# A change to a kernel

A Trainium2 kernel in raw Bass. Each change is traced through the code before it is run; then its result is given, and at the end why.

## The inputs

From the reference program:

~~~python
kernel_name = 'mk_pixart_seq_d4_seqx_r8_f0dda6'
~~~

The reference program's inputs, by name, type and shape:

~~~text
x: float32 [8, 256, 128]
cond_1024: float32 [8, 128]
ctx_768: float32 [8, 64, 96]
L0_xcond_n1_w: float32 [128, 256]
L0_xcond_n1_b: float32 [256]
L0_xcond_n2_w: float32 [128, 256]
L0_xcond_n2_b: float32 [256]
L0_xcond_n3_w: float32 [128, 256]
L0_xcond_n3_b: float32 [256]
L0_xcond_q1: float32 [128, 1024]
L0_xcond_k1: float32 [128, 1024]
L0_xcond_v1: float32 [128, 1024]
L0_xcond_o1_w: float32 [1024, 128]
L0_xcond_o1_b: float32 [128]
L0_xcond_q2: float32 [128, 1024]
L0_xcond_k2: float32 [96, 1024]
L0_xcond_v2: float32 [96, 1024]
L0_xcond_o2_w: float32 [1024, 128]
L0_xcond_o2_b: float32 [128]
L0_xcond_ff_w1: float32 [128, 1024]
L0_xcond_ff_b1: float32 [1024]
L0_xcond_ff_w2: float32 [512, 128]
L0_xcond_ff_b2: float32 [128]
L1_xcond_W_ada: float32 [128, 768]
L1_xcond_b_ada: float32 [768]
L1_xcond_W_qkv: float32 [128, 384]
L1_xcond_b_qkv: float32 [384]
L1_xcond_W_proj: float32 [128, 128]
L1_xcond_b_proj: float32 [128]
L1_xcond_W_ctx: float32 [96, 128]
L1_xcond_b_ctx: float32 [128]
L1_xcond_W_q: float32 [128, 128]
L1_xcond_W_k: float32 [128, 128]
L1_xcond_W_v: float32 [128, 128]
L1_xcond_W_out: float32 [128, 128]
L1_xcond_b_out: float32 [128]
L1_xcond_W_fc1: float32 [128, 512]
L1_xcond_b_fc1: float32 [512]
L1_xcond_W_fc2: float32 [512, 128]
L1_xcond_b_fc2: float32 [128]
L2_xcond_ln1_w: float32 [128]
L2_xcond_ln1_b: float32 [128]
L2_xcond_g1_w: float32 [128, 128]
L2_xcond_g1_b: float32 [128]
L2_xcond_b1_w: float32 [128, 128]
L2_xcond_b1_b: float32 [128]
L2_xcond_ln2_w: float32 [128]
L2_xcond_ln2_b: float32 [128]
L2_xcond_g2_w: float32 [128, 128]
L2_xcond_g2_b: float32 [128]
L2_xcond_b2_w: float32 [128, 128]
L2_xcond_b2_b: float32 [128]
L2_xcond_sa_wq: float32 [128, 1024]
L2_xcond_sa_wkv: float32 [128, 2048]
L2_xcond_sa_wo: float32 [1024, 128]
L2_xcond_sa_bo: float32 [128]
L2_xcond_ca_lnc_w: float32 [96]
L2_xcond_ca_lnc_b: float32 [96]
L2_xcond_ca_wq: float32 [128, 1024]
L2_xcond_ca_wkv: float32 [96, 2048]
L2_xcond_ca_wo: float32 [1024, 128]
L2_xcond_ca_bo: float32 [128]
L2_xcond_ff_w1: float32 [128, 512]
L2_xcond_ff_b1: float32 [512]
L2_xcond_ff_w2: float32 [512, 128]
L2_xcond_ff_b2: float32 [128]
L3_xcond_ln1_w: float32 [128]
L3_xcond_ln1_b: float32 [128]
L3_xcond_ln2_w: float32 [128]
L3_xcond_ln2_b: float32 [128]
L3_xcond_ln3_w: float32 [128]
L3_xcond_ln3_b: float32 [128]
L3_xcond_Wqkv: float32 [128, 384]
L3_xcond_bqkv: float32 [384]
L3_xcond_Wos: float32 [128, 128]
L3_xcond_bos: float32 [128]
L3_xcond_Wq: float32 [128, 128]
L3_xcond_bq: float32 [128]
L3_xcond_Wk: float32 [96, 128]
L3_xcond_bk: float32 [128]
L3_xcond_Wv: float32 [96, 128]
L3_xcond_bv: float32 [128]
L3_xcond_Woc: float32 [128, 128]
L3_xcond_boc: float32 [128]
L3_xcond_W1: float32 [128, 512]
L3_xcond_b1: float32 [512]
L3_xcond_W2: float32 [512, 128]
L3_xcond_b2: float32 [128]
L3_xcond_Wmod: float32 [128, 768]
L3_xcond_bmod: float32 [768]
~~~

## The kernel

This version passes the check below. Parts that the changes do not touch are left out, as marked.

~~~python
import concourse.bass as bass
from concourse import mybir
from contextlib import ExitStack
import numpy as np
F32 = mybir.dt.float32
ACT = mybir.ActivationFunctionType
ALU = mybir.AluOpType
AXX = mybir.AxisListType.X
NB, N, D = 8, 256, 128
J, CD = 64, 96
H = 16
P = 128
NT = N // P
STREAMS = 2
NORMS = 11
WEIGHTS = [
    [("q1", 1, 1024), ("k1", 1, 1024), ("v1", 1, 1024), ("o1_w", 8, 128), ("q2", 1, 1024), ("k2", 1, 1024),
     ("v2", 1, 1024), ("o2_w", 8, 128), ("ff_w1", 1, 1024), ("ff_w2", 4, 128)],
    [("W_qkv", 1, 384), ("W_proj", 1, 128), ("W_ctx", 1, 128), ("W_q", 1, 128), ("W_k", 1, 128), ("W_v", 1, 128),
     ("W_out", 1, 128), ("W_fc1", 1, 512), ("W_fc2", 4, 128)],
    [("sa_wq", 1, 1024), ("sa_wkv", 1, 2048), ("sa_wo", 8, 128), ("ca_wq", 1, 1024), ("ca_wkv", 1, 2048),
     ("ca_wo", 8, 128), ("ff_w1", 1, 512), ("ff_w2", 4, 128)],
# ... lines 23 to 25 left out
MODS = (
# ... lines 27 to 31 left out
MOD_BIAS = (
# ... lines 33 to 37 left out
VECS = [(0, "ff_b1", 8), (1, "b_qkv", 3), (1, "b_ctx", 1), (1, "b_fc1", 4), (2, "ca_lnc_w", 1), (2, "ca_lnc_b", 1),
        (2, "ff_b1", 4), (3, "bqkv", 3), (3, "bq", 1), (3, "bk", 1), (3, "bv", 1), (3, "b1", 4)]
OUT_BIAS = [(0, "o1_b"), (0, "o2_b"), (0, "ff_b2"), (1, "b_proj"), (1, "b_out"), (1, "b_fc2"),
            (2, "sa_bo"), (2, "ca_bo"), (2, "ff_b2"), (3, "bos"), (3, "boc"), (3, "b2")]
BLOCKS = [
    dict(kind="self", layer=0, norm=0, hd=64, q=("q1", 0), k=("k1", 0), v=("v1", 0), o="o1_w"),
    dict(kind="cross", layer=0, norm=1, hd=64, q=("q2", 0), k=("k2", 0), v=("v2", 0), o="o2_w"),
    dict(kind="ff", layer=0, norm=2, w1="ff_w1", b1="ff_b1", w2="ff_w2", act="glu"),
    dict(kind="self", layer=1, norm=3, hd=8, q=("W_qkv", 0), k=("W_qkv", 128), v=("W_qkv", 256), o="W_proj",
         bq=("b_qkv", 0), bk=("b_qkv", 1), bv=("b_qkv", 2)),
    dict(kind="cross", layer=1, norm=4, hd=8, q=("W_q", 0), k=("W_k", 0), v=("W_v", 0), o="W_out", project=True),
    dict(kind="ff", layer=1, norm=5, w1="W_fc1", b1="b_fc1", w2="W_fc2", act="tanh"),
    dict(kind="self", layer=2, norm=6, hd=64, q=("sa_wq", 0), k=("sa_wkv", 0), v=("sa_wkv", 1024), o="sa_wo",
         rope=True),
    dict(kind="cross", layer=2, norm=6, hd=64, q=("ca_wq", 0), k=("ca_wkv", 0), v=("ca_wkv", 1024), o="ca_wo",
         rope=True, normed=True),
    dict(kind="ff", layer=2, norm=7, w1="ff_w1", b1="ff_b1", w2="ff_w2", act="erf"),
    dict(kind="self", layer=3, norm=8, hd=8, q=("Wqkv", 0), k=("Wqkv", 128), v=("Wqkv", 256), o="Wos",
         bq=("bqkv", 0), bk=("bqkv", 1), bv=("bqkv", 2)),
    dict(kind="cross", layer=3, norm=9, hd=8, q=("Wq", 0), k=("Wk", 0), v=("Wv", 0), o="Woc",
         bq=("bq", 0), bk=("bk", 0), bv=("bv", 0)),
    dict(kind="ff", layer=3, norm=10, w1="W1", b1="b1", w2="W2", act="erf"),
]
EPS = [1e-5, 1e-6, 1e-5, 1e-5]
LENGTH = [{("self", 64): 60, ("self", 8): 52, ("cross", 64): 32, ("cross", 8): 32, ("ff", 0): 12}[
    b["kind"], b.get("hd", 0)] for b in BLOCKS]
START = [sum(LENGTH[:k]) for k in range(len(BLOCKS) + 1)]
BATCH_TIME = START.pop()
AHEAD = 1
STEP = {64: 5, 8: 4}
ORDER8 = [(4 * (2 * (p % 2)) + p // 2, 4 * (2 * (p % 2) + 1) + p // 2) for p in range(8)]
CONSTS = dict(ident=128, mask16=16, mask64=2, mask_rope=2, cos_q=N, sin_q=N, cos_k=N, sin_k=N)
def columns(sizes):
    at, out = 0, {}
    for name, n in sizes:
        out[name] = (at, at + n)
        at += n
    return out, at
WCOLS = [columns([(n, c * w) for n, c, w in ws]) for ws in WEIGHTS]
CCOLS = columns(CONSTS.items())
VCOLS = columns([("mod_bias", 2 * NORMS), ("ln_w", NORMS), ("ln_b", NORMS), ("cond", NB)]
                + [((la, n), c) for la, n, c in VECS])
class Signal:
    def __init__(self, sem, counts):
        self.sem, self.counts, self.n = sem, counts, 0
    def mark(self, *label):
        self.n += 1
        assert self.counts.setdefault(label, self.n) == self.n, label
        return self.sem, 1
    def at(self, *label):
        return self.sem, self.counts.get(label, 1)
def in_turn(*programs):
    times = [next(g) for g in programs]
    while min(times) < float("inf"):
        s = times.index(min(times))
        following = next(programs[s], float("inf"))
        assert following >= times[s], "a stream's steps must come in the order of their times"
        times[s] = following
def program(nc, t, counts):
    ctx = ExitStack()
    with ctx:
        def sb(name, shape):
            return ctx.enter_context(nc.sbuf_tensor(name, shape, F32))
# ... lines 101 to 103 left out
        weights = [sb(f"weights{la}", [P, WCOLS[la][1]]) for la in range(4)]
        mod_all = sb("mod_all", [P, NB, 2 * NORMS])
        silu = sb("silu", [P, 4, NB])
        minus_half = sb("minus_half", [P, 2])
        def const(name):
            a, b = CCOLS[0][name]
            return consts[:, a:b]
        def vec(key, i=0, n=1):
            a = VCOLS[0][key][0] + i
            return vecs[:, a:a + n]
        def w(layer, name, rows=P):
            a, b = WCOLS[layer][0][name]
            return weights[layer][0:rows, a:b]
# ... lines 117 to 120 left out
        S = []
        for s in range(STREAMS):
            b = Stream()
            b.x = sb(f"x{s}", [P, NT, D])
            b.y = sb(f"y{s}", [P, NT, D])
            b.xb = sb(f"x_plus_bias{s}", [P, NT, D])
            b.xn = sb(f"x_normed{s}", [P, NT, D])
            b.hT = sb(f"hT{s}", [P, N])
            b.mod = sb(f"mod{s}", [P, 2 * NORMS])
# ... lines 130 to 148 left out
            b.bank = {n: ctx.enter_context(nc.psum_tensor(f"psum_{n}{s}", [P, 512], F32)) for n in ("A", "B", "T", "O")}
            S.append(b)
        def sem(name):
            x = ctx.enter_context(nc.semaphore(name))
            return x
# ... lines 154 to 156 left out
        pre_act, pre_dve, pre_pe = sem("pre_act"), sem("pre_dve"), sem("pre_pe")
        names = ("x_loaded", "ctx_loaded", "stored", "tensor_done", "scalar_done", "vector_done", "gpsimd_done")
        phase_sems = {(n, s): sem(f"{n}{s}") for s in range(STREAMS) for n in names}
        def begin(phase):
            for s, b in enumerate(S):
                b.x_loaded, b.ctx_loaded, b.stored = (phase_sems[n, s] for n in names[:3])
                b.pe, b.act, b.dve, b.pool = (
                    Signal(phase_sems[n, s], counts.setdefault((phase, n, s), {})) for n in names[3:])
        def end():
            numbers = sorted(x.num for x in phase_sems.values())
            assert numbers[-1] - numbers[0] + 1 == len(numbers)
            nc.vector.sem_clear(range(numbers[0], numbers[-1] + 1))
            nc.all_engine_barrier()
        mod_w = S[0].kk[:, 0:2 * NORMS * D]
        with nc.Block() as block:
            @block.sync
            def _(sp):
                sp.dma_start(vecs[:, :], t["vecs"]).then_inc(mods_loaded, 16)
                sp.dma_start(mod_w, t["mod_w"]).then_inc(mods_loaded, 16)
                sp.dma_start(consts[:, :], t["consts"]).then_inc(consts_loaded, 16)
                sp.dma_start(out_bias[:, :, :].rearrange("p k d -> p (k d)"),
                             t["out_bias"].partition_broadcast(P)).then_inc(consts_loaded, 16)
                for la in range(4):
                    sp.dma_start(weights[la][:, :], t[f"weights{la}"]).then_inc(weights_loaded[la], 16)
                sp.wait_ge(consts_loaded, 32)
                sp.wait_ge(mods_loaded, 32)
            @block.scalar
            def _(act):
                act.wait_ge(mods_loaded, 32)
                nc.scalar.activation(silu[:, 0, :], vec("cond", 0, NB), ACT.Exp, scale=-1.0).then_inc(pre_act, 1)
            @block.tensor
            def _(pe):
                ps = S[0].bank["A"]
                pe.wait_ge(mods_loaded, 32)
                pe.wait_ge(pre_dve, 4)
                for j, (la, _, _) in enumerate(MODS):
                    rhs = silu[:, 3, :] if la in (1, 3) else vec("cond", 0, NB)
                    last = nc.tensor.matmul(ps[:, j * NB:(j + 1) * NB], mod_w[:, j * D:(j + 1) * D], rhs,
                                            start=True, stop=True)
                last.then_inc(pre_pe, 1)
            @block.vector
            def _(dve):
                nc.vector.memset(minus_half[:, :], -0.5).then_inc(pre_dve, 1)
                dve.wait_ge(pre_act, 1)
                nc.vector.tensor_scalar(silu[:, 1, :], silu[:, 0, :], 1.0, None, ALU.add).then_inc(pre_dve, 1)
                dve.wait_ge(pre_dve, 2)
                nc.vector.reciprocal(silu[:, 2, :], silu[:, 1, :]).then_inc(pre_dve, 1)
                dve.wait_ge(pre_dve, 3)
                dve.wait_ge(mods_loaded, 32)
                nc.vector.tensor_tensor(silu[:, 3, :], silu[:, 2, :], vec("cond", 0, NB), ALU.mult).then_inc(pre_dve, 1)
                dve.wait_ge(pre_pe, 1)
                m = mod_all[:, :, :].rearrange("p b j -> p j b")
                nc.vector.tensor_tensor(m, S[0].bank["A"][:, 0:2 * NORMS * NB].rearrange("p (j b) -> p j b", b=NB),
                                        vec("mod_bias", 0, 2 * NORMS).unsqueeze(2).broadcast_to([P, 2 * NORMS, NB]),
                                        ALU.add).then_inc(pre_dve, 1)
                sc = mod_all[:, :, 0:2 * NORMS:2]
                sh = mod_all[:, :, 1:2 * NORMS:2]
                tmp = S[0].p[:, 0, 0:NB * NORMS].rearrange("p (b m) -> p b m", b=NB)
                dve.wait_ge(pre_dve, 5)
                nc.vector.tensor_scalar(tmp, sc, 1.0, None, ALU.add).then_inc(pre_dve, 1)
                dve.wait_ge(pre_dve, 6)
                nc.vector.tensor_tensor(sc, tmp, vec("ln_w", 0, NORMS).unsqueeze(1).broadcast_to([P, NB, NORMS]),
                                        ALU.mult).then_inc(pre_dve, 1)
                tmp2 = S[0].p[:, 1, 0:NB * NORMS].rearrange("p (b m) -> p b m", b=NB)
                nc.vector.tensor_tensor(tmp2, tmp, vec("ln_b", 0, NORMS).unsqueeze(1).broadcast_to([P, NB, NORMS]),
                                        ALU.mult).then_inc(pre_dve, 1)
                dve.wait_ge(pre_dve, 8)
                nc.vector.tensor_tensor(sh, sh, tmp2, ALU.add).then_inc(pre_dve, 1)
        last_k = len(BLOCKS) - 1
        def tensor_program(s, pe, plan):
            b = S[s]
            reader = {}
            def claim(name, sig, *label):
                if name in reader:
                    pe.wait_ge(*reader[name])
                reader[name] = sig.at(*label)
                return b.bank[name]
            def mm(out, lhsT, rhs, start=True, stop=True):
                return nc.tensor.matmul(out, lhsT, rhs, start=start, stop=stop)
            def tr(out, in_, n=P):
                return nc.tensor.transpose(out, in_, ident[0:n, 0:n])
            def mm_swapped(out, lhsT, rhs):
                mm(out[0:64, :], lhsT[:, 64:P], rhs)
                return mm(out[64:P, :], lhsT[:, 0:64], rhs)
            for n, (k, t0) in enumerate(plan):
                blk = BLOCKS[k]
                kind, la = blk["kind"], blk["layer"]
                yield t0 + 2
                T = claim("T", b.act, k, "hT")
                for ti in range(NT):
                    pe.wait_ge(*b.dve.at(k, "xn", ti))
                    last = tr(T[:, ti * P:(ti + 1) * P], b.xn[:, ti, :])
                last.then_inc(*b.pe.mark(k, "xnT"))
                pe.wait_ge(weights_loaded[la], 16)
                ctxT = b.ctxT
                if kind == "cross":
                    if k == 1 and s == 0:
                        pe.wait_ge(b.ctx_loaded, 32)
                    if blk.get("normed"):
                        yield t0 + 2.5
                        O = claim("O", b.act, k, "ctx_nT")
                        pe.wait_ge(*b.dve.at(k, "ctx_n"))
                        tr(O[0:CD, 0:J], b.ctx_n[:, :], J).then_inc(*b.pe.mark(k, "ctxT"))
                        ctxT = b.ctx_nT[0:CD, :]
                    if blk.get("project"):
                        yield t0 + 2.5
                        O = claim("O", b.act, k, "ctx_nT")
                        mm(O[:, 0:2 * J], w(la, "W_ctx", CD), b.ctxT[:, :]).then_inc(*b.pe.mark(k, "ctxT"))
                        ctxT = b.ctx_nT
                rows = P if blk.get("project") else CD
                if kind in ("self", "cross"):
                    wq = w(la, blk["q"][0])[:, blk["q"][1]:]
                    hd, rope = blk["hd"], blk.get("rope")
                    q_maker = b.pool if rope else b.act if hd == 64 else b.dve
                    if kind == "cross":
                        yield t0 + 2.8
                        wk = w(la, blk["k"][0], rows)[:, blk["k"][1]:]
                        wv = w(la, blk["v"][0], rows)[:, blk["v"][1]:]
                        if k == 7 or k == 4:
                            pe.wait_ge(*b.act.at(k, "ctx_nT"))
                        if hd == 64:
                            A = claim("A", b.dve, k, "k_cos" if rope else "k")
# ... lines 279 to 281 left out
                            if rope:
                                B = claim("B", b.dve, k, "k_sin")
# ... lines 284 to 286 left out
                            for half in range(2):
                                B = claim("BA"[half], b.act, k, "v", half)
                                mm(B[:, :], ctxT[:, :], wv[:, half * 512:(half + 1) * 512])\
                                    .then_inc(*b.pe.mark(k, "v", half))
                        else:
                            A = claim("A", b.act, k, "k_plain")
                            mm(A[:, 0:J], wk[:, 0:P], ctxT[:, 0:J]).then_inc(*b.pe.mark(k, "k"))
                            B = claim("B", b.dve, k, "v")
# ... lines 295 to 297 left out
                    if hd == 64:
                        for g in range(4):
# ... lines 300 to 302 left out
                            for r, name in enumerate(names):
                                A = claim(name, *((b.dve, k, ("q_cos", "q_sin")[r], g) if rope else (b.act, k, "q", g)))
# ... lines 305 to 309 left out
                            if kind == "self":
                                wk = w(la, blk["k"][0])[:, blk["k"][1]:]
                                names = ("T", "O") if rope else ("BO"[g % 2],)
                                for r, name in enumerate(names):
                                    A = claim(name, b.dve, k, *((("k_cos", "k_sin")[r], g) if rope else ("k", g)))
# ... lines 315 to 319 left out
                    else:
                        A = claim("A", b.dve, k, "q", 0)
                        mm(A[:, 0:N], wq[:, 0:P], b.hT[:, :]).then_inc(*b.pe.mark(k, "q", 0))
                        if kind == "self":
                            wk = w(la, blk["k"][0])[:, blk["k"][1]:]
                            A = claim("B", b.act, k, "k_plain")
                            mm(A[:, 0:N], wk[:, 0:P], b.hT[:, :]).then_inc(*b.pe.mark(k, "k", 0))
                    if kind == "self":
                        wv = w(la, blk["v"][0])[:, blk["v"][1]:]
                        if hd == 64:
                            for ti in range(NT):
                                yield t0 + 9 + ti
                                for half in range(2):
                                    A = claim(("AT", "BO")[half][ti], b.act, k, "v", ti, half)
                                    mm(A[:, :], b.hT[:, ti * P:(ti + 1) * P], wv[:, half * 512:(half + 1) * 512])\
                                        .then_inc(*b.pe.mark(k, "v", ti, half))
                        else:
                            A = claim("T", b.dve, k, "v")
# ... lines 338 to 340 left out
                if kind == "self":
                    t1 = t0 + 12
                    for p in range(8 + 1):
                        if p < 8:
# ... lines 345 to 352 left out
                            for ti in range(NT):
                                A = claim("AB"[ti], b.act, k, "exp", p, ti)
                                qc = b.qT[:, p if hd == 64 else 0, ti * P:(ti + 1) * P]
                                mm(A[:, :], qc, b.kk[:, p * 512:(p + 1) * 512]).then_inc(*b.pe.mark(k, "scores", p, ti))
                        if p > 0:
                            r = p - 1
                            if hd == 8 and p == 8:
                                yield t1 + STEP[hd] * p + 0.6
                                T = claim("T", b.act, k, "R")
                                pe.wait_ge(*b.dve.at(k, "spread"))
                                for ti in range(NT):
                                    last = tr(T[:, ti * P:(ti + 1) * P], b.xn[:, ti, :])
                                last.then_inc(*b.pe.mark(k, "R"))
                            for h2 in range(2):
                                yield t1 + STEP[hd] * p + 1 + h2
                                T = claim("T", (b.act, b.dve)[h2], k, "pT", r, h2)
# ... lines 369 to 378 left out
                            if hd == 64 or r == 0:
                                O = claim("O", *((b.act, k, "attn", r) if hd == 64 else (b.dve, k, "attn_n")))
# ... lines 381 to 389 left out
                            for kt in range(NT):
                                for h2 in range(2):
# ... lines 392 to 396 left out
                                    else:
                                        h = ORDER8[r][h2]
                                        q0 = 32 * (h // 4)
                                        last = mm(O[q0:q0 + 32, 0:N], b.v[:, kt * 512 + h * 32:kt * 512 + h * 32 + 32],
                                                  rhs, kt == 0 and r < 2, kt == NT - 1 and r >= 6)
                            last.then_inc(*b.pe.mark(k, "PV", r))
                if kind == "cross":
                    t1 = t0 + 10
                    for half in range(2):
# ... lines 406 to 410 left out
                        for ti in range(NT):
                            A = claim("AB"[ti], *((b.dve, k, "sub", half, ti) if ti == 0 else (b.act, k, "exp", half, ti)))
# ... lines 413 to 419 left out
                    for half in range(2):
                        for i in range(2):
                            yield t1 + 8 + 6 * half + 3 * i
                            T = claim("T", (b.act, b.dve)[i], k, "pT", half, i)
# ... lines 424 to 435 left out
                            if hd == 64 or g == 0:
                                O = claim("O", *((b.act, k, "attn", g) if hd == 64 else (b.dve, k, "attn_n")))
# ... lines 438 to 453 left out
                            if hd == 8 and g == 1:
                                yield t1 + 13.5
                                T = claim("T", b.act, k, "R")
# ... lines 457 to 460 left out
                if kind == "ff":
# ... lines 462 to 465 left out
                    for i, c0 in enumerate(chunks):
                        if i == 2:
                            A = claim("TO"[i - 2], b.dve, k, "hidden", c0 + 1)
                        elif i == 3:
                            A = claim("TO"[i - 2], b.dve, k, "hidden", c0 + 1)
                        else:
                            A = claim("AB"[i], b.act, k, "gelu", c0 % 4 + 1)
# ... lines 473 to 476 left out
                O = claim("O", b.dve, k, "x")
# ... lines 478 to 490 left out
        def scalar_program(s, eng, plan):
            b = S[s]
            def act(out, in_, func=ACT.Identity, **kw):
                return nc.scalar.activation(out, in_, func, **kw)
            for n, (k, t0) in enumerate(plan):
# ... lines 496 to 515 left out
                def bias(name):
                    return vec((la, blk[name][0]), blk[name][1]) if name in blk else 0.0
                if kind == "cross":
# ... lines 519 to 527 left out
                    else:
                        eng.wait_ge(*b.pe.at(k, "k"))
                        act(b.p[:, 0, 0:J], b.bank["A"][:, 0:J], bias=bias("bk")).then_inc(*b.act.mark(k, "k_plain"))
                if kind == "self" and hd == 8:
                    yield t0 + 4.1
                    eng.wait_ge(*b.pe.at(k, "k", 0))
                    act(b.p[:, 0, 0:N], b.bank["B"][:, 0:N], bias=bias("bk")).then_inc(*b.act.mark(k, "k_plain"))
                if kind in ("self", "cross") and hd == 64 and not rope:
                    for g in range(4):
                        yield t0 + 4.1 + 1.2 * g
                        eng.wait_ge(*b.pe.at(k, "q", g))
                        act(b.qT[:, 2 * g:2 * g + 2, :], b.bank["AT"[g % 2]][:, :].rearrange("p (c n) -> p c n", c=2), ACT.Copy, scale=0.125)\
                            .then_inc(*b.act.mark(k, "q", g))
                if kind == "self" and hd == 64:
                    for ti in range(NT):
                        yield t0 + 9.1 + ti
# ... lines 544 to 547 left out
                if kind == "self":
                    t1 = t0 + 12
                    for p in range(8 + 1):
                        if p > 0:
                            r = p - 1
                            if p == 8 and hd == 8:
                                yield t1 + STEP[hd] * p + 0.7
                                eng.wait_ge(*b.pe.at(k, "R"))
# ... lines 556 to 561 left out
                        if p < 8:
# ... lines 563 to 565 left out
                            for ti in range(NT):
# ... lines 567 to 572 left out
                                last.then_inc(*b.act.mark(k, "exp", p, ti))
                        if p > 0 and (hd == 64 or p == 8):
                            yield t1 + STEP[hd] * p + 3.6
                            if hd == 64:
# ... lines 577 to 581 left out
                if kind == "cross":
# ... lines 583 to 594 left out
                    for half in range(2):
                        for i in range(2):
                            g = 2 * half + i
                            if i == 0:
# ... lines 599 to 602 left out
                                act(b.pT[:, i, :], b.bank["T"][:, :], ACT.Copy).then_inc(*b.act.mark(k, "pT", half, i))
                            if hd == 8 and g == 1:
                                yield t1 + 13.6
                                eng.wait_ge(*b.pe.at(k, "R"))
# ... lines 607 to 620 left out
                    func = ACT.Gelu_apprx_tanh if blk["act"] == "tanh" else ACT.Gelu
                    for c in range(4):
                        eng.wait_ge(*b.pe.at(k, "h1", c // 2))
                        out = b.p[:, 0, c * N:(c + 1) * N] if glu else b.qT[:, c, :]
                        act(out, b.bank["AB"[c // 2]][:, (c % 2) * N:(c % 2 + 1) * N], func,
                            bias=vec((la, blk["b1"]), c + (4 if glu else 0))).then_inc(*b.act.mark(k, "gelu", c))
        def vector_program(s, eng, plan, turn):
            b = S[s]
            v = nc.vector
            def spread(ap, n):
                return ap.unsqueeze(2).broadcast_to([ap.shape[0], ap.shape[1], n])
            for n, (k, t0) in enumerate(plan):
                blk = BLOCKS[k]
                kind, la, m = blk["kind"], blk["layer"], blk["norm"]
                hd, rope = blk.get("hd"), blk.get("rope")
                yield t0 + 0.1
                if k == 0:
                    if n:
                        eng.wait_ge(*b.act.at(last_k, "hT"))
                    v.tensor_copy(b.mod[:, :].unsqueeze(1), mod_all[:, bass.ds(turn * STREAMS + s, 1), :])\
                        .then_inc(*b.dve.mark("mod"))
                    eng.wait_ge(b.x_loaded, 16)
                elif n:
                    eng.wait_ge(*b.dve.at(k - 1, "x"))
                if k == 6 and s == 0:
                    eng.wait_ge(b.ctx_loaded, 32)
                for ti in range(NT):
                    v.bn_stats(b.stats[:, ti, :], b.x[:, ti, :]).then_inc(*b.dve.mark(k, "stats", ti))
                for ti in range(NT):
                    eng.wait_ge(*b.dve.at(k, "stats", ti))
                    v.bn_aggr(b.mv[:, ti, :], b.stats[:, ti, :]).then_inc(*b.dve.mark(k, "mv", ti))
                if blk.get("normed"):
                    v.bn_stats(b.cstats[:, :], b.ctx[:, :]).then_inc(*b.dve.mark(k, "cstats"))
                    eng.wait_ge(*b.dve.at(k, "cstats"))
                    v.bn_aggr(b.cmv[:, :], b.cstats[:, :]).then_inc(*b.dve.mark(k, "cmv"))
                yield t0 + 1
                eng.wait_ge(*b.dve.at(k, "mv", 1))
                eng.wait_ge(*b.pool.at(k, "rstd"))
                for ti in range(NT):
                    v.tensor_scalar(b.xn[:, ti, :], b.x[:, ti, :], b.mv[:, ti, 0:1], b.rstd[:, ti:ti + 1],
                                    ALU.subtract, ALU.mult).then_inc(*b.dve.mark(k, "xn", ti))
                if blk.get("normed"):
                    eng.wait_ge(*b.pool.at(k, "crstd"))
                    v.tensor_scalar(b.ctx_n[:, :], b.ctx[:, :], b.cmv[:, 0:1], b.cve[:, 1:2],
                                    ALU.subtract, ALU.mult).then_inc(*b.dve.mark(k, "ctx_n"))
                if kind == "cross" and hd == 64:
                    yield t0 + 2.85
                    kv = b.kk[:, 0:16 * J].rearrange("p (c h n) -> p c h n", c=8, h=2)
                    src = b.bank["A"][:, :].rearrange("p (c n) -> p c n", c=8)
                    if rope:
# ... lines 671 to 681 left out
                        src = t1_.rearrange("p (c n) -> p c n", c=8)
                        eng.wait_ge(*b.pool.at(k, "k_sum"))
                    else:
                        eng.wait_ge(*b.pe.at(k, "k"))
# ... lines 686 to 688 left out
                    last.then_inc(*b.dve.mark(k, "k"))
                if kind == "cross" and hd == 8:
                    yield t0 + 2.95
                    eng.wait_ge(*b.act.at(k, "k_plain"))
# ... lines 693 to 695 left out
                    eng.wait_ge(*b.pe.at(k, "v"))
                    eng.wait_ge(*b.pool.at(k, "v_zero"))
                    bank = b.bank["B"][:, 0:D].rearrange("p (g j d) -> p g j d", g=4, j=4)
                    out = b.v[:, 0:256].rearrange("p (g i c) -> p g i c", g=4, i=2)
# ... lines 700 to 702 left out
                    last.then_inc(*b.dve.mark(k, "v"))
                if kind in ("self", "cross") and hd == 64 and (rope or kind == "self"):
                    for g in range(4):
                        yield t0 + 4.2 + 1.2 * g
                        if rope:
                            cos, sin = table["q"]
                            if g:
                                eng.wait_ge(*b.pool.at(k, "q", g - 1))
                            for r, (tab, bank, name, src) in enumerate(
                                    ((cos, "A", "q_cos", "q"), (sin, "B", "q_sin", "q_swapped"))):
                                eng.wait_ge(*b.pe.at(k, src, g))
# ... lines 714 to 720 left out
                        if rope:
                            cos, sin = table["k"]
                            if g:
                                eng.wait_ge(*b.dve.at(k, "k", g - 1))
                            for r, (tab, bank, name, src) in enumerate(
                                    ((cos, "T", "k_cos", "k"), (sin, "O", "k_sin", "k_swapped"))):
                                eng.wait_ge(*b.pe.at(k, src, g))
                                v.tensor_tensor(b.p[:, 1, r * 512:(r + 1) * 512].rearrange("p (c n) -> p c n", c=2),
                                                b.bank[bank][:, :].rearrange("p (c n) -> p c n", c=2),
                                                tab.unsqueeze(1).broadcast_to([P, 2, N]), ALU.mult)\
                                    .then_inc(*b.dve.mark(k, name, g))
                            eng.wait_ge(*b.pool.at(k, "k_sum", g))
                            src = b.p[:, 1, 0:512].rearrange("p (c n) -> p c n", c=2)
                        else:
# ... lines 735 to 739 left out
                        last.then_inc(*b.dve.mark(k, "k", g))
                if kind in ("self", "cross") and hd == 8:
                    yield t0 + 4.2
                    eng.wait_ge(*b.pe.at(k, "q", 0))
# ... lines 744 to 746 left out
                    if kind == "self":
                        eng.wait_ge(*b.pe.at(k, "v"))
                        eng.wait_ge(*b.pool.at(k, "v_zero"))
                        bank = b.bank["T"][:, 0:N].rearrange("p (t g j d) -> p t g j d", t=2, g=4, j=4)
                        out = b.v[:, 0:1024].rearrange("p (t g j c) -> p t g j c", t=2, g=4, j=4)
# ... lines 752 to 760 left out
                if kind == "self":
                    t1 = t0 + 12
                    for p in range(8 + 1):
                        if p < 8:
                            yield t1 + STEP[hd] * p + 0.2
                            if p == 0 and hd == 8:
                                eng.wait_ge(*b.dve.at(k, "kmask", 7))
                            for ti in range(NT):
                                eng.wait_ge(*b.pe.at(k, "scores", p, ti))
                                c = p * 4 + ti * 2
                                v.tensor_reduce(b.nm[:, c:c + 2], b.bank["AB"[ti]][:, :].rearrange("p (h n) -> p h n", h=2),
                                                AXX, ALU.max, negate=True).then_inc(*b.dve.mark(k, "max", p, ti))
                        if p > 0:
                            r = p - 1
# ... lines 775 to 779 left out
                        if p < 8:
# ... lines 781 to 784 left out
                            if hd == 8:
                                if p == 7:
                                    eng.wait_ge(*b.dve.at(k, "rsum", 7))
                                    rs = b.rs[:, :].rearrange("p (j i t h) -> p j i t h", j=4, i=2, t=NT)
                                    out = b.xn[:, :, :].rearrange("p t (i h j d) -> p t i h j d", i=2, h=2, j=4)
                                    for ti in range(NT):
                                        for i in range(2):
# ... lines 792 to 806 left out
                if kind == "cross":
                    t1 = t0 + 10
                    for half in range(2):
                        for ti in range(NT):
# ... lines 811 to 813 left out
                            bank = b.bank["AB"[ti]][:, :].rearrange("p (h n) -> p h n", h=8)
                            v.tensor_reduce(b.nm[:, c:c + 8], bank, AXX, ALU.max, negate=True)\
                                .then_inc(*b.dve.mark(k, "max", half, ti))
                            if ti:
# ... lines 818 to 838 left out
                    for half in range(2):
                        if hd == 8 and half == 0:
                            yield t1 + 9.5
                            eng.wait_ge(*b.dve.at(k, "rsum", 1, 1))
                            for ti in range(NT):
                                rs = b.rs[:, :].rearrange("p (f t h) -> p f t h", f=2, t=NT)[:, :, ti, :]
                                out = b.xn[:, ti, :].rearrange("p (f h d) -> p f h d", f=2, h=8)
                                last = v.tensor_copy(out, rs.unsqueeze(3).broadcast_to([P, 2, 8, 8]))
                            last.then_inc(*b.dve.mark(k, "spread"))
# ... lines 848 to 852 left out
                    if hd == 8:
# ... lines 854 to 856 left out
                        v.tensor_tensor(b.qT[:, 1, :], b.bank["O"][:, 0:N], b.hT[:, :], ALU.mult)\
                            .then_inc(*b.dve.mark(k, "attn_n"))
                if kind == "ff" and blk["act"] == "glu":
                    yield t0 + 4.2
                    for c in range(4):
# ... lines 862 to 867 left out
                eng.wait_ge(*b.pe.at(k, "out"))
                eng.wait_ge(*b.pool.at(k, "xb"))
                v.tensor_tensor((b.y if k == last_k else b.x)[:, :, :], b.bank["O"][:, 0:NT * D].rearrange("p (t d) -> p t d", t=NT), b.xb[:, :, :],
                                ALU.add).then_inc(*b.dve.mark(k, "x"))
        def gpsimd_program(s, eng, plan):
            b = S[s]
            g_ = nc.gpsimd
            for n, (k, t0) in enumerate(plan):
                blk = BLOCKS[k]
                kind, la = blk["kind"], blk["layer"]
                hd, rope = blk.get("hd"), blk.get("rope")
                yield t0 + 0.5
                eng.wait_ge(*b.dve.at(k, "mv", 1))
                g_.tensor_scalar(b.ve[:, :], b.mv[:, :, 1], EPS[la], None, ALU.add).then_inc(*b.pool.mark(k, "ve"))
                eng.wait_ge(*b.pool.at(k, "ve"))
                g_.tensor_tensor(b.rstd[:, :], b.ve[:, :], minus_half[:, 0:NT], ALU.pow).then_inc(*b.pool.mark(k, "rstd"))
                if blk.get("normed"):
                    eng.wait_ge(*b.dve.at(k, "cmv"))
                    g_.tensor_scalar(b.cve[:, 0:1], b.cmv[:, 1:2], EPS[la], None, ALU.add).then_inc(*b.pool.mark(k, "cve"))
                    eng.wait_ge(*b.pool.at(k, "cve"))
                    g_.tensor_tensor(b.cve[:, 1:2], b.cve[:, 0:1], minus_half[0:J, 0:1], ALU.pow)\
                        .then_inc(*b.pool.mark(k, "crstd"))
                if hd == 8:
                    g_.memset(b.v[:, 0:1024], 0.0).then_inc(*b.pool.mark(k, "v_zero"))
                if kind == "cross" and rope:
                    yield t0 + 2.86
                    eng.wait_ge(*b.dve.at(k, "k_sin"))
                    t1_, t2_ = b.p[:, 1, 0:512], b.p[:, 1, 512:1024]
                    g_.tensor_tensor(t1_, t1_, t2_, ALU.add).then_inc(*b.pool.mark(k, "k_sum"))
                if rope:
                    for g in range(4):
                        yield t0 + 4.3 + 1.2 * g
                        eng.wait_ge(*b.dve.at(k, "q_sin", g))
                        half = b.p[:, 0, :].rearrange("p (r c n) -> p r c n", r=2, c=2)
                        g_.tensor_tensor(b.qT[:, 2 * g:2 * g + 2, :], half[:, 0], half[:, 1], ALU.add)\
                            .then_inc(*b.pool.mark(k, "q", g))
                        if kind == "self":
                            eng.wait_ge(*b.dve.at(k, "k_sin", g))
                            t1_, t2_ = b.p[:, 1, 0:512], b.p[:, 1, 512:1024]
                            g_.tensor_tensor(t1_, t1_, t2_, ALU.add).then_inc(*b.pool.mark(k, "k_sum", g))
                yield t0 + LENGTH[k] - 6
                g_.tensor_tensor(b.xb[:, :, :], b.x[:, :, :],
                                 out_bias[:, k, :].unsqueeze(1).broadcast_to([P, NT, D]), ALU.add)\
                    .then_inc(*b.pool.mark(k, "xb"))
        def load(sp, b, batch):
            at = bass.ds(batch, 1)
            sp.dma_start(b.x[:, :, :], t["x"][at].rearrange("o (t p) d -> p (o t) d", p=P)).then_inc(b.x_loaded, 16)
            sp.dma_start(b.ctx[:, :], t["ctx"][at].rearrange("o j c -> (o j) c")).then_inc(b.ctx_loaded, 16)
            sp.dma_start(b.ctxT[:, :], t["ctxT"][at].rearrange("o c j -> (o c) j")).then_inc(b.ctx_loaded, 16)
        def store(sp, b, batch):
            at = bass.ds(batch, 1)
            sp.wait_ge(*b.dve.at(last_k, "x"))
            sp.dma_start(t["out"][at].rearrange("o (t p) d -> p (o t) d", p=P), b.y[:, :, :]).then_inc(b.stored, 16)
        everything = list(enumerate(START))
        lead = START[AHEAD]
        rest = [(k, time - lead) for k, time in everything[AHEAD:]]
        following = [(k, BATCH_TIME - lead + time) for k, time in everything[:AHEAD]]
        def side_by_side(phase, turn, last):
            begin(phase)
            plans = [everything, rest if last else rest + following]
            with nc.Block() as block:
                @block.sync
                def _(sp):
                    load(sp, S[0], turn * STREAMS)
                    if not last:
                        b = S[1]
                        sp.wait_ge(*b.dve.at(last_k, "xn", 1))
                        sp.wait_ge(*b.pool.at(last_k, "xb"))
                        sp.wait_ge(*b.pe.at(last_k - 1, "v"))
                        load(sp, b, turn * STREAMS + 3)
                    store(sp, S[1], turn * STREAMS + 1)
                    store(sp, S[0], turn * STREAMS)
                    for b in S:
                        sp.wait_ge(b.stored, 16)
                    if not last:
                        sp.wait_ge(S[1].ctx_loaded, 32)
                @block.tensor
                def _(pe):
                    in_turn(*[tensor_program(s, pe, plans[s]) for s in range(STREAMS)])
                @block.scalar
                def _(act):
                    in_turn(*[scalar_program(s, act, plans[s]) for s in range(STREAMS)])
                @block.vector
                def _(dve):
                    in_turn(vector_program(0, dve, plans[0], turn), vector_program(1, dve, plans[1], turn + 1))
                @block.gpsimd
                def _(pool):
                    in_turn(*[gpsimd_program(s, pool, plans[s]) for s in range(STREAMS)])
            end()
        begin("lead")
        with nc.Block() as block:
            @block.sync
            def _(sp):
                load(sp, S[1], 1)
                sp.wait_ge(S[1].ctx_loaded, 32)
            @block.tensor
            def _(pe):
                in_turn(tensor_program(1, pe, everything[:AHEAD]))
            @block.scalar
            def _(act):
                in_turn(scalar_program(1, act, everything[:AHEAD]))
            @block.vector
            def _(dve):
                in_turn(vector_program(1, dve, everything[:AHEAD], 0))
            @block.gpsimd
            def _(pool):
                in_turn(gpsimd_program(1, pool, everything[:AHEAD]))
        end()
        turns = NB // STREAMS
        with nc.Fori(0, turns - 1) as turn:
            side_by_side("loop", turn, False)
        side_by_side("last", turns - 1, True)
def packed(inputs):
    def arr(layer, name):
        return np.asarray(inputs[f"L{layer}_xcond_{name}"])
    def rows(a, chunks):
        out = np.zeros((P, chunks * a.shape[1]), a.dtype)
        if chunks == 1:
            out[:a.shape[0]] = a
        else:
            out[:] = a.reshape(chunks, P, a.shape[1]).transpose(1, 0, 2).reshape(P, -1)
        return out
    rotated = np.arange(1024).reshape(8, 2, 32, 2).transpose(0, 3, 1, 2).reshape(-1)
    order = {"sa_wq": rotated, "ca_wq": rotated}
    order["sa_wkv"] = order["ca_wkv"] = np.concatenate([rotated, np.arange(1024, 2048)])
    t = {}
    for la, ws in enumerate(WEIGHTS):
        t[f"weights{la}"] = np.concatenate(
            [rows(arr(la, n)[:, order[n]] if n in order else arr(la, n), c) for n, c, _ in ws], 1)
    t["mod_w"] = np.concatenate([arr(la, n)[:, c * P:(c + 1) * P] for la, n, c in MODS], 1)
    vec = [arr(la, n)[c * P:(c + 1) * P][:, None] for la, n, c in MOD_BIAS]
    one, zero = np.ones((P, 1), np.float32), np.zeros((P, 1), np.float32)
    vec += [one] * 6 + [arr(2, n)[:, None] for n in ("ln1_w", "ln2_w")] + [arr(3, f"ln{i}_w")[:, None] for i in (1, 2, 3)]
    vec += [zero] * 6 + [arr(2, n)[:, None] for n in ("ln1_b", "ln2_b")] + [arr(3, f"ln{i}_b")[:, None] for i in (1, 2, 3)]
    vec.append(np.asarray(inputs["cond_1024"]).T)
    for la, n, c in VECS:
        a = arr(la, n)
        if a.shape[0] < P:
            a = np.concatenate([a, np.zeros(P - a.shape[0], a.dtype)])
        vec.append(a.reshape(c, P).T)
    t["vecs"] = np.concatenate(vec, 1)
    t["out_bias"] = np.concatenate([arr(la, n) for la, n in OUT_BIAS])
    t["x"] = np.asarray(inputs["x"])
    t["ctx"] = np.asarray(inputs["ctx_768"])
    ctxT = t["ctx"].transpose(0, 2, 1)
    t["ctxT"] = np.concatenate([ctxT, ctxT], 2)
    part = np.arange(P)
    half = 64
    inv = (np.float32(1.0) / np.float32(10000.0) ** (np.arange(0, half, 2, dtype=np.float32) / np.float32(half)))
    ang = (np.arange(N, dtype=np.float32)[:, None] * inv[None, :].astype(np.float32)).astype(np.float32)
    cos = np.cos(ang).astype(np.float32)[:, part % 32].T
    sin = np.sin(ang).astype(np.float32)[:, part % 32].T * np.where(part < 64, -1, 1)[:, None].astype(np.float32)
    consts = dict(
        ident=np.eye(P), mask16=(part[:, None] // 8 == np.arange(16)[None, :]),
        mask64=(part[:, None] // 64 == np.arange(2)[None, :]),
        mask_rope=(part[:, None] // 32 % 2 == np.arange(2)[None, :]), cos_q=cos * np.float32(0.125), sin_q=sin * np.float32(0.125), cos_k=cos, sin_k=sin)
    t["consts"] = np.concatenate([np.asarray(consts[n], np.float32) for n in CONSTS], 1)
    return {n: np.ascontiguousarray(a) for n, a in t.items()}
def kernel(**inputs):
    import concourse.bacc as _bacc
    from concourse.bass_utils import run_bass_kernel_spmd as _run
    arrays = packed(inputs)
    counts = {}
    for _ in range(2):
        nc = _bacc.Bacc("TRN2", target_bir_lowering=False, num_devices=1)
        t = {n: nc.dram_tensor(f"in_{n}", a.shape, F32, kind="ExternalInput").ap() for n, a in arrays.items()}
        t["out"] = nc.dram_tensor("out_0", (NB, N, D), F32, kind="ExternalOutput").ap()
        program(nc, t, counts)
    r = _run(nc, [{f"in_{n}": a for n, a in arrays.items()}], core_ids=[0])
    return r.results[0]["out_0"]
~~~

## The check

Each version is built for the chip and then run in the instruction-level simulator with its race detector on. The run must end, and the outputs must be finite and agree with the reference within bounds. A version can fail by a data race, a semaphore race, a deadlock, NaN or inf, wrong values, a read of memory that it has not written, or a refusal by the build. The simulator fills memory that was never written with NaN and refuses most reads of bytes that still belong to an earlier tile.

## Change 1, to the kernel above

~~~diff
--- before.py
+++ after.py
@@ -62,8 +62,8 @@
 LENGTH = [{("self", 64): 60, ("self", 8): 52, ("cross", 64): 32, ("cross", 8): 32, ("ff", 0): 12}[
     b["kind"], b.get("hd", 0)] for b in BLOCKS]
 START = [sum(LENGTH[:k]) for k in range(len(BLOCKS) + 1)]
-BATCH_TIME = START.pop()
-AHEAD = 1
+START.pop()
+LAG = 7
 STEP = {64: 5, 8: 4}
 ORDER8 = [(4 * (2 * (p % 2)) + p // 2, 4 * (2 * (p % 2) + 1) + p // 2) for p in range(8)]
 CONSTS = dict(ident=128, mask16=16, mask64=2, mask_rope=2, cos_q=N, sin_q=N, cos_k=N, sin_k=N)
@@ -918,29 +918,19 @@
             at = bass.ds(batch, 1)
             sp.wait_ge(*b.dve.at(last_k, "x"))
             sp.dma_start(t["out"][at].rearrange("o (t p) d -> p (o t) d", p=P), b.y[:, :, :]).then_inc(b.stored, 16)
-        everything = list(enumerate(START))
-        lead = START[AHEAD]
-        rest = [(k, time - lead) for k, time in everything[AHEAD:]]
-        following = [(k, BATCH_TIME - lead + time) for k, time in everything[:AHEAD]]
-        def side_by_side(phase, turn, last):
-            begin(phase)
-            plans = [everything, rest if last else rest + following]
+        plans = [[(k, LAG * s + time) for k, time in enumerate(START)] for s in range(STREAMS)]
+        with nc.Fori(0, NB // STREAMS) as turn:
+            begin("loop")
             with nc.Block() as block:
                 @block.sync
                 def _(sp):
-                    load(sp, S[0], turn * STREAMS)
-                    if not last:
-                        b = S[1]
-                        sp.wait_ge(*b.dve.at(last_k, "xn", 1))
-                        sp.wait_ge(*b.pool.at(last_k, "xb"))
-                        sp.wait_ge(*b.pe.at(last_k - 1, "v"))
-                        load(sp, b, turn * STREAMS + 3)
-                    store(sp, S[1], turn * STREAMS + 1)
-                    store(sp, S[0], turn * STREAMS)
+                    for s, b in enumerate(S):
+                        load(sp, b, turn * STREAMS + s)
+                    for s, b in enumerate(S):
+                        store(sp, b, turn * STREAMS + s)
                     for b in S:
+                        sp.wait_ge(b.ctx_loaded, 32)
                         sp.wait_ge(b.stored, 16)
-                    if not last:
-                        sp.wait_ge(S[1].ctx_loaded, 32)
                 @block.tensor
                 def _(pe):
                     in_turn(*[tensor_program(s, pe, plans[s]) for s in range(STREAMS)])
@@ -949,34 +939,11 @@
                     in_turn(*[scalar_program(s, act, plans[s]) for s in range(STREAMS)])
                 @block.vector
                 def _(dve):
-                    in_turn(vector_program(0, dve, plans[0], turn), vector_program(1, dve, plans[1], turn + 1))
+                    in_turn(*[vector_program(s, dve, plans[s], turn) for s in range(STREAMS)])
                 @block.gpsimd
                 def _(pool):
                     in_turn(*[gpsimd_program(s, pool, plans[s]) for s in range(STREAMS)])
             end()
-        begin("lead")
-        with nc.Block() as block:
-            @block.sync
-            def _(sp):
-                load(sp, S[1], 1)
-                sp.wait_ge(S[1].ctx_loaded, 32)
-            @block.tensor
-            def _(pe):
-                in_turn(tensor_program(1, pe, everything[:AHEAD]))
-            @block.scalar
-            def _(act):
-                in_turn(scalar_program(1, act, everything[:AHEAD]))
-            @block.vector
-            def _(dve):
-                in_turn(vector_program(1, dve, everything[:AHEAD], 0))
-            @block.gpsimd
-            def _(pool):
-                in_turn(gpsimd_program(1, pool, everything[:AHEAD]))
-        end()
-        turns = NB // STREAMS
-        with nc.Fori(0, turns - 1) as turn:
-            side_by_side("loop", turn, False)
-        side_by_side("last", turns - 1, True)
 def packed(inputs):
     def arr(layer, name):
         return np.asarray(inputs[f"L{layer}_xcond_{name}"])
~~~

### Trace

1. The diff, hunk by hunk.
   - Constants: `BATCH_TIME = START.pop()` becomes a bare `START.pop()`, and `AHEAD = 1` becomes `LAG = 7`.
   - Plans: `everything`, `rest` and `following` give way to `plans`, with all 12 blocks for both streams and stream 1 shifted by 7.
   - Control: `side_by_side` and its two calls become one `nc.Fori(0, NB // STREAMS)` with `begin("loop")`. Semaphores: `phase_sems`.
   - Sync program: both streams load at the head (`b.x`, `b.ctx`, `b.ctxT`), store in the order 0, 1, then wait on `ctx_loaded` and `stored`.
   - Vector: stream 1 now gets `turn` in place of `turn + 1`, so the `mod_all` index changes.
   - Removed: the "lead" block, with its load of batch 1 and its `sp.wait_ge(S[1].ctx_loaded, 32)`.

2. Constants. `START` is built with `range(len(BLOCKS) + 1)`, so it has 13 entries and the pop leaves 12. `BATCH_TIME` and `AHEAD` had their only printed uses in the removed lines. `enumerate(START)` gives k = 0..11. This closes.

3. Batch indices. The loads use `turn * STREAMS + s`: turn 0 gives 0 and 1, turn 2 gives 4 and 5, turn 3 gives 6 and 7. The stores use the same expression. NB = 8, so every batch is covered once and none is out of range.

4. Modulation row. `mod_all[:, bass.ds(turn * STREAMS + s, 1), :]` with s = 1 and `turn` gives rows 1, 3, 5, 7. The old `turn + 1` gave row 2·turn + 3, which matched the early load of the next batch. The new row matches the new load, so no values go wrong here.

5. Does block 0 overwrite something the last turn still reads? With n = 0, `if n: eng.wait_ge(*b.act.at(last_k, "hT"))` is skipped. The previous turn's reader of `b.mod` is in the previous Block, and `end()` puts `nc.all_engine_barrier()` between them. The new `load` into `b.x` is likewise after that barrier. `b.y` is safe because `sp.wait_ge(b.stored, 16)` runs for both streams before the Block ends.

6. Semaphore counts. Per turn, `x_loaded` takes 16 from one DMA and the vector waits for 16 at k = 0. `ctx_loaded` takes 16 + 16 = 32, and sync waits for the full 32 before the clear. `stored` takes 16. The labels under ("loop", n, s) are each marked once, as each k occurs once in each plan, so `counts.setdefault(label, self.n) == self.n` holds. In the second build pass `at` reads the filled counts. The clear follows the Block, with all DMA increments already waited on by sync. No semaphore race shows.

7. Can the merge order deadlock? `in_turn` picks the smallest time. Each stream's steps keep their relative times, and stream 1 adds a constant 7. The streams have separate Signals and separate banks: four names times two streams, each [P, 512] F32 = 2048 bytes, makes eight banks. Every engine merges by the same clock. A printed pair such as PE `t0 + 2` waiting for vector `t0 + 1` keeps its order under the shift: for stream 1 at k = 0 it is 9 after 8. On sync, all six loads are issued before the first store wait. No cycle appears in the printed lines.

8. Who orders the context loads before their readers? The order issued by sync in a turn is x0, ctx0, ctxT0, x1, ctx1, ctxT1. The tensor program reads `b.ctxT` in block 1, through `ctxT = b.ctxT` and, for example, `mm(B[:, :], ctxT[:, :], wv[...])`. Its guard is `if k == 1 and s == 0: pe.wait_ge(b.ctx_loaded, 32)`. For s = 0 the wait is emitted. For s = 1 the condition is false and nothing is emitted.

9. Does another wait cover stream 1? Each candidate is taken in turn.
   - `eng.wait_ge(b.x_loaded, 16)` on the vector engine covers x1 only. The ctx1 and ctxT1 DMAs are issued after x1, and the Trainium skill's DMA page says completion is not FIFO per issuing engine, with only the completion semaphore giving the order.
   - The PE wait on `S[0].ctx_loaded` counts ctx0 and ctxT0, issued earlier and on another semaphore.
   - `if k == 6 and s == 0` on the vector engine again excludes stream 1.
   - The new `sp.wait_ge(b.ctx_loaded, 32)` comes after both stores on sync. The store of stream 1 waits for `b.dve.at(last_k, "x")`, so this wait follows the readers and signals none of them.
   - `weights_loaded[la]` concerns the weights.
   Nothing printed orders ctxT1's write before the PE read.

10. Was it ordered before? The old sync program loaded batch 1 in the "lead" Block and waited `S[1].ctx_loaded` to 32 there, and the loop ended with `if not last: sp.wait_ge(S[1].ctx_loaded, 32)`. Block 1 of stream 1 then always ran in a later Block, after `all_engine_barrier`. That is why the guards say `s == 0`. The change puts load and read in one Block and leaves the guards alone.

11. Turn by turn. At turn 0, stream 1's block 1 starts at plan time 7 + 60 = 67, and its first PE read comes near 69.8. In simulated time the six small loads have probably landed by then, so the bytes would be right and NaN is unlikely. Turn 2 and turn 3 have the same gap, where a late DMA would leave the previous batch's context. The absence of ordering is the same on all four turns. Part of the cross key matmul is left out, but the printed value matmul reads the same `ctxT`.

12. Second site: at k = 6, `v.bn_stats(b.cstats[:, :], b.ctx[:, :])` is first emitted under `if blk.get("normed")`, which is true at k = 7. For s = 1 it reads ctx1 with no wait on `ctx_loaded` on the vector engine either. The same applies to `v.tensor_scalar(b.ctx_n[:, :], b.ctx[:, :], ...)`.

   The first phrase of this step is corrected: the `s == 0` wait sits at k = 6, while the reads are at k = 7 only.

13. Other hazards of the removed blocks. The preamble's last write to `mod_all` is followed by a Block end before the new loop, the same kind of boundary that preceded "lead". `mod_w` in `S[0].kk` is read in the preamble only. No operand, engine or shape is new, so the build has nothing fresh to refuse.

14. Weighing. Indices, modulation rows, counts, clears and bank use hold. One fault is present on every schedule: the DMA write of stream 1's `ctxT` and the PE read in block 1 have no happens-before edge, with stream 1's `ctx` and the vector engine as a second pair. Timing would likely give right values, so the race detector should speak first. The forecast is a data race.

Verdict before the run: it fails with a data race (chance of passing: 5 in 100).

### Result

The version failed with a data race.

~~~text
RaceCondition: Single-core race (core 0)
READ(ctxT1) without proper synchronization with prior op WRITE(ctxT1) that updates ctx_loaded1 to 32, but this READ only waited on ctx_loaded1 >= 0. The prior op is SDMA packets on HWDGE queue of SP (qSPDynamicHW) engines 0,1,2,3,4,5,6,7,8,9,10,11,12,13,14,15 (#13 on engine 0).
Prior Instruction I-179 :  SP DMACopy out=[dt.float32@ctxT1_set:[[128, 96], [1, 128]], R64[SP_bcreg0_lo:SP_bcreg0_hi]] in=[dt.float32@in_ctxT_set:R[SP_tmp_177][[128, 96], [1, 128]], R64[SP_bcreg0_lo:SP_bcreg0_hi]] queue=qSPDynamicHW mode=Copy oob_is_err=True cce_op=AluOpType.bypass single_packet=False ant_dge_precooked=True  update:S[ctx_loaded1]+=16
Current Instruction I-728 :  PE Matmult wait:S[scalar_done1]>=37 out=[dt.float32@psum_A1_set:[[512, 128], [1, 64]]] in=[dt.float32@ctxT1_set:[[128, 96], [1, 64]], dt.float32@weights0_set+5120:[[9728, 96], [1, 128]]] start_tensor_calc=True stop_tensor_calc=True tile_size=(128, 128) tile_position=(0, 0) 
~~~

## Trying a fix

Steps 8 and 9 found this fault. The message's write is stream 1's `ctxT` load, I-179, raising `ctx_loaded1` to 32; PE's read, I-728, waited on it for 0. Step 12's `ctx` pair has the same slip, so both `s == 0` guards go.

~~~diff
--- before.py
+++ after.py
@@ -251,5 +251,5 @@
                 ctxT = b.ctxT
                 if kind == "cross":
-                    if k == 1 and s == 0:
+                    if k == 1:
                         pe.wait_ge(b.ctx_loaded, 32)
                     if blk.get("normed"):
@@ -643,5 +643,5 @@
                 elif n:
                     eng.wait_ge(*b.dve.at(k - 1, "x"))
-                if k == 6 and s == 0:
+                if k == 6:
                     eng.wait_ge(b.ctx_loaded, 32)
                 for ti in range(NT):
~~~

PE now waits for the full 32 on `ctx_loaded1` before block 1 reads `ctxT`, and the vector engine does so before block 7 reads `ctx`. Both loads are issued before any store wait, so neither wait can block for ever. No count changes, and the clear still follows the Block. What remains is a second fault behind the first: the merge order under `LAG = 7` rests partly on left-out lines. A pass is likely. Chance of passing: 91 in 100.

The patched version passed the check.

The check found no race, deadlock or wrong value in the patched version, so the second fault that the try left open did not appear; the patched version was not run on a chip. The patch cures the fault with real waits ahead of the reads. The second hunk is probably not needed beside the first. PE's wait for 32 counts both context loads, and in block 1 the vector engine runs `eng.wait_ge(*b.pe.at(k, "out"))`, before it reads `b.ctx` in block 7; the line that marks `out` on PE is left out. Neither hunk was run alone, so the run does not prove the need of the second.

## Why change 1 failed

The deciding rule is from the Trainium skill's DMA page: a DMA's data has landed only once its full completion count has arrived, and completion is not FIFO per issuing engine. Before the change, sync's wait for 32 and the `nc.all_engine_barrier()` after it protected stream 1's reads. A chip has no ordering here either and may read stale context, though the long gap makes that unlikely; not run.

The trace in hindsight. The forecast was right, by the true cause; steps 8 to 10 decided it. Step 6 is false in "with all DMA increments already waited on by sync": sync waits on `ctx_loaded` and `stored`, while `x_loaded` is waited on by the vector engine, still before the clear. Step 12 misplaced the `bn_stats` read at k = 6 and corrected itself to k = 7. Step 8 argued from the printed value matmul; the message shows a matmul into `psum_A1` with 64 columns, likely the key matmul, whose lines are left out. The result settles the `ctxT` pair. The second pair, `b.ctx` on the vector engine, is not named by the message. It had no order in change 1; in the patched version PE's wait probably orders it already, and `if k == 6:` does so directly.

To carry over. When a load moves from an earlier Block into the Block of its readers, check in every stream that each read is ordered after a wait for the load's full completion count, either on the reading engine itself or on another engine that it then waits for. Guards such as `s == 0` may have relied on the wait and barrier that the change removes.
